# A change to a kernel

A Trainium2 kernel in raw Bass. Each change is traced through the code before it is run; then its result is given, and at the end why.

## The inputs

From the reference program:

~~~python
kernel_name = 'mk_xattn_ffn_d1_seqx_r4_268c5f'
~~~

The reference program's inputs, by name, type and shape:

~~~text
x: float32 [2, 1024, 256]
ctx_1024: float32 [2, 77, 256]
mask_BxSxS2_bk1: bool [2, 1024, 77]
L0_xattn_Wq: float32 [256, 1024]
L0_xattn_Wk: float32 [256, 1024]
L0_xattn_Wv: float32 [256, 1024]
L0_xattn_Wo: float32 [1024, 256]
L0_xattn_bo: float32 [256]
L0_ffn_w1: float32 [8, 704, 256]
L0_ffn_w2: float32 [8, 256, 704]
L0_ffn_w3: float32 [8, 704, 256]
L0_ffn_new_w1: float32 [1, 704, 256]
L0_ffn_new_w2: float32 [1, 256, 704]
L0_ffn_new_w3: float32 [1, 704, 256]
L0_ffn_gate_weight: float32 [8, 256]
L0_ffn_new_gate_weight: float32 [1, 256]
L0_ffn_gate_bias: float32 [1]
~~~

## The kernel

This version passes the check below. Parts that the changes do not touch are left out, as marked.

~~~python
from contextlib import ExitStack
import itertools
import numpy as np
import concourse.bass as bass
from concourse import mybir
F32, F16, BF16 = mybir.dt.float32, mybir.dt.float16, mybir.dt.bfloat16
I32, U32, U8 = mybir.dt.int32, mybir.dt.uint32, mybir.dt.uint8
ALU = mybir.AluOpType
ACT = mybir.ActivationFunctionType
AX = mybir.AxisListType
P = 128
B, N, D = 2, 1024, 256
T = B * N
J = 77
# ... lines 15 to 21 left out
KD = D // P
E9 = 9
HID = 704
HC = 6
HB = 2 * HID // P
HCUT = HID // P * P
NT = T // P
# ... lines 29 to 31 left out
W13C = KD * 2 * HID
WC = W13C + HC * D
# ... lines 34 to 39 left out
QC = WC // 4
# ... lines 41 to 47 left out
def at_least(eng, sem, n):
    if n > 0:
        eng.wait_ge(sem, n)
def build(nc, x, ctxT, mask, wq, wk, wv, wo, bo, wt, gate, gbias, consts, out):
    with ExitStack() as ctx:
        def sb(name, shape, dt):
            return ctx.enter_context(nc.sbuf_tensor(name, shape, dt))
        def sem(name):
            return ctx.enter_context(nc.semaphore(name))
        def sems(name, n):
            return [sem(f"{name}{k}") for k in range(n)]
        acc = out
        xn2_rows = nc.dram_tensor("xn2_rows", [TR, D], F32, kind="Internal").ap()
        w_all = sb("w_all", [P, E9 * 2 * WC], F16)
# ... lines 62 to 65 left out
        iota16 = sb("iota16", [P, P], F16)
        bo_b = sb("bo_b", [P, D], F32)
        gb_b = sb("gb_b", [P, E9], F32)
        gate_sb = sb("gate_sb", [P, KD, E9], F32)
# ... lines 70 to 80 left out
        stage = sb("stage", [P, SLOTS, QC], F32)
        WORK = 37328
        work = sb("work", [P, WORK], mybir.dt.uint8)
        ps = ctx.enter_context(nc.psum_tensor("ps", [P, 8, 512], F32))
        def view(base, off, shape, dt):
            n = int(np.prod(shape)) * mybir.dt.size(dt)
            v = base[:, off:off + n].bitcast(dt)
            names = "abcd"[:len(shape)]
            if len(shape) > 1:
                v = v.rearrange(f"p ({' '.join(names)}) -> p {' '.join(names)}", **dict(zip(names[1:], shape[1:])))
            return v, off + n
        LATE = EARLY * 2 * WC
        late = w_all[:, LATE:]
        def lview(off, shape, dt):
            n = int(np.prod(shape)) * mybir.dt.size(dt)
            v = late[:, off // 2:(off + n) // 2].bitcast(dt)
            names = "abcd"[:len(shape)]
            if len(shape) > 1:
                v = v.rearrange(f"p ({' '.join(names)}) -> p {' '.join(names)}", **dict(zip(names[1:], shape[1:])))
            return v, off + n
        A_BLK, M_BLK, B_BLK = KD * HJ, TPB * J, NCH * D
        BLOCK = 2 * A_BLK + M_BLK + B_BLK
        blocks = late[:, 0:B * BLOCK].rearrange("p (b n) -> p b n", b=B)
        a_hi, a_lo = (blocks[:, :, s * A_BLK:(s + 1) * A_BLK].rearrange("p b (k n) -> p k b n", k=KD) for s in range(2))
        maskb = late.bitcast(BF16)[:, 0:B * BLOCK].rearrange("p (b n) -> p b n", b=B)[:, :, 2 * A_BLK:2 * A_BLK + M_BLK]
        maskb = maskb.rearrange("p b (i j) -> p b i j", j=J)
# ... lines 107 to 117 stand in the diff
        assert o <= v1_end, (o, v1_end)
        o = 0
        ebuf1, o = view(work, o, [HJP], F32)
        mask32, _ = view(work, o, [NT * J // 4], U32)
        mask8 = mask32.bitcast(U8).rearrange("p (i j) -> p i j", j=J)
        pt_h, o = view(work, o, [NCH, P], F16)
        pt_l, o = view(work, o, [NCH, P], F16)
        b_lo, o = view(work, o, [B, NCH, D], F16)
        xrb, o = view(work, o, [2, D], F32)
        x1b, o = view(work, o, [2, D], F32)
        xn2b, o = view(work, o, [2, D], F32)
        xn2t, o = view(work, o, [KD, P], F32)
        ROUTE = o
        xbuf, o = view(work, o, [2, D], F32)
        xnb, o = view(work, o, [2, D], F32)
        ROUTE_MID = o
        ebuf0, o = view(work, o, [HJP], F32)
        ROUTE_END = o
        mx, o = view(work, o, [2, HEADS], F32)
        rs, o = view(work, o, [2, HEADS], F32)
        rr, o = view(work, o, [2, HEADS], F32)
        st6, o = view(work, o, [2, 6], F32)
        mv2, o = view(work, o, [2, 2], F32)
        ve2, o = view(work, o, [2, 1], F32)
        rstd2, o = view(work, o, [2, 1], F32)
        assert o <= WORK, o
        ebuf = [ebuf0, ebuf1]
        o = 0
        xg, o = view(work, o, [2, D], F32)
        xs, o = view(work, o, [2, 2 * D], F16)
        xt, o = view(work, o, [2, 2 * KD, P], F16)
        sg, o = view(work, o, [2, HID], F32)
        hs, o = view(work, o, [2, HB * P], F16)
        ht, o = view(work, o, [2, HB, P], F16)
        yb, o = view(work, o, [2, D], F32)
        V2 = 2 * NT * 3 // 4
        vhot2b, o = view(work, o, [2 * NT - V2, P], F16)
        assert o <= ROUTE, o
# ... lines 156 to 162 left out
        vhot2a, o = sview(o, [V2, P], F16)
        u2, o = sview(o, [2, NT, 3, NF2], F16)
        assert o <= SLOTS * QC * 4, o
        pro = w_all[:, 2 * WC:LATE]
# ... lines 167 to 174 left out
        wq_sb, o = pview(o, [INNER // P, D], F32)
        wk_sb, o = pview(o, [KD, INNER], F32)
        wv_sb, o = pview(o, [KD, INNER], F32)
        wo_sb, o = pview(o, [INNER // P, D], F32)
        ctx_sb, o = pview(o, [KD, B * J], F32)
        kt, o = pview(o, [PAIRS, B * J], F32)
        vz, o = pview(o, [3, B, HJP], F32)
        assert o <= 5 * 2 * WC * 2, o
# ... lines 183 to 185 left out
        assert 4 * NT + 12 + NF <= P
        x_all = w_all[:, 0:NT * D * 2].bitcast(F32).rearrange("p (i d) -> p i d", d=D)
        R = {}
        o = ROUTE
        for name, shape, dt in [
# ... lines 191 to 195 left out
            ("val", [2, 2, NT], F16), ("pad", [NF2], F32), ("cws", [NF2], F32),
            ("ef", [NF2], F32), ("u1", [2, K1, 3, NF1], F16),
        ]:
            if name == "sel":
                assert o <= ROUTE_MID, (o, ROUTE_MID)
            if name == "slot":
                R["ecmp"], _ = view(work, o, [NF2, E9], F32)
            if name == "u1":
                R["ueq2"], o2 = view(work, o, [2, NT, NF2], F16)
            R[name], o = view(work, o, shape, dt)
# ... lines 206 to 208 left out
        assert max(o, o2) <= ROUTE_END, (o, o2, ROUTE_END)
        con_in, bc_in, ctx_in, mask_in = (sem(n) for n in ("con_in", "bc_in", "ctx_in", "mask_in"))
        wk_in, wq_in, wv_in = sems("wk_in", 3), sems("wq_in", 4), sems("wv_in", 2)
        wo_in, xall_in, half_mm, bo_in = sems("wo_in", 2), sems("xall_in", 3), sem("half_mm"), sem("bo_in")
        setup = sem("setup")
        cpy = sem("cpy")
        mask_ok = sem("mask_ok")
        stats1, stat1_ok, rstd1 = sem("stats1"), sem("stat1_ok"), sem("rstd1")
        vz_ok, kv_mm, k_ok = (sem(n) for n in ("vz_ok", "kv_mm", "k_ok"))
        v_half = sems("v_half", 2)
        a_mm, a_hi_ok, a_lo_ok = sem("a_mm"), sem("a_hi_ok"), sem("a_lo_ok")
        b_mm, b_hi_ok, b_lo_ok = sem("b_mm"), sem("b_hi_ok"), sem("b_lo_ok")
        w_in = sems("w_in", SLOTS)
        w_sc_ok, w_hi_ok, w_lo_ok = sem("w_sc_ok"), sem("w_hi_ok"), sem("w_lo_ok")
        x_in, xr_in = sems("x_in", 2), sems("xr_in", 2)
        x1_out, xn2_out, xn2_late = sems("x1_out", 2), sems("xn2_out", 2), sems("xn2_late", 2)
        xn_ok, xt_mm, xh_ok, xl_ok, sc_mm = (sem(n) for n in ("xn_ok", "xt_mm", "xh_ok", "xl_ok", "sc_mm"))
        max_ok, sub_ok, exp_ok, sum_ok, rec_ok, norm_ok = (sem(n) for n in (
            "max_ok", "sub_ok", "exp_ok", "sum_ok", "rec_ok", "norm_ok"))
        pt_mm, ph_ok, pl_ok, out_mm, xb_ok, x1_ok = (sem(n) for n in ("pt_mm", "ph_ok", "pl_ok", "out_mm", "xb_ok", "x1_ok"))
        st_ok, mv_ok, ve_ok, rstd_ok, xn2_ok = (sem(n) for n in ("st_ok", "mv_ok", "ve_ok", "rstd_ok", "xn2_ok"))
        xn2t_mm, xn2t_ok, gate_mm, lg_ok = (sem(n) for n in ("xn2t_mm", "xn2t_ok", "gate_mm", "lg_ok"))
# ... lines 231 to 236 stand in the diff
        zero_ok, zero_out, clear = sem("zero_ok"), sem("zero_out"), sem("clear")
        g_in, s_out = sems("g_in", 2), sems("s_out", 2)
        fxh_ok, fxl_ok, w13_mm, silu_ok, h_ok = (sem(n) for n in (
            "fxh_ok", "fxl_ok", "w13_mm", "silu_ok", "h_ok"))
        hh_ok, hl_ok, w2_mm, y_ok = (sem(n) for n in ("hh_ok", "hl_ok", "w2_mm", "y_ok"))
        xt_in, ht_in = sems("xt_in", 2), sems("ht_in", 2)
        end_mm, endh_ok, endl_ok = sem("end_mm"), sem("endh_ok"), sem("endl_ok")
        xv = x.rearrange("(i p) d -> i p d", p=P)
        LAG_OUT, LAG_X1, LAG_XN2, LAG_G = 2, 3, 4, 5
# ... lines 246 to 253 stand in the diff
        Y_BANKS, END_BANKS, T_END = (7, 4), (5, 6), NF - 1
        end_lo = xt[:, T_END % 2, 0, :]
        def onf(s, lag):
            return 0 <= s - lag < NF
        def turned(eng, t):
            n = t // 2 + (t % 2)
            if t >= 0 and n > 0:
                eng.wait_ge(xt_in[t % 2], 16 * n)
        W_LAST = W_STEP + 2 * EARLY - W_PRE // 2 + 1
        def on_w(n):
            return W_STEP <= n < W_LAST
        def w_at(n):
            return W_PRE + 2 * (n - W_STEP)
        def w_place(c):
# ... lines 268 to 272 left out
        def w_chunk(c, plane):
            q = w_place(c)
            off = (q // 4) * 2 * WC + plane * WC + (q % 4) * QC
            return w_all[:, off:off + QC]
        def stored(eng, i):
            if i < 0:
                return
            if i < K1:
                eng.wait_ge(xn2_out[i % 2], 16 * (i // 2 + 1))
            else:
                eng.wait_ge(xn2_late[i % 2], 16 * ((i - K1) // 2 + 1))
# ... lines 284 to 308 left out
        def _(sp):
            half = INNER // 2
            sp.dma_start(ctx_sb, ctxT.rearrange("(k p) j -> p k j", p=P)).then_inc(ctx_in, 16)
            for g in range(3):
                cols = slice(K_CUTS[g] * P, K_CUTS[g + 1] * P)
                sp.dma_start(wk_sb[:, :, cols], wk[:, cols].rearrange("(k p) n -> p k n", p=P)).then_inc(wk_in[g], 16)
            x_tiles = x.rearrange("(i p) d -> p i d", p=P)
            def load_x_all(g):
                i0, i1 = X_CUTS[g], X_CUTS[g + 1]
                sp.dma_start(x_all[:, i0:i1], x_tiles[:, i0:i1]).then_inc(xall_in[g], 16)
            def load_wv(g):
                sp.dma_start(wv_sb[:, :, g * half:(g + 1) * half],
                             wv[:, g * half:(g + 1) * half].rearrange("(k p) n -> p k n", p=P)).then_inc(wv_in[g], 16)
            for g in range(4):
                sp.dma_start(wq_sb[:, 2 * g:2 * g + 2],
                             wq[2 * g * P:2 * (g + 1) * P].rearrange("(m p) n -> p m n", p=P)).then_inc(wq_in[g], 16)
                if g == 0:
                    sp.wait_ge(wk_in[1], 16)
                    load_x_all(0)
                if g == 1:
                    sp.dma_start(con[:], consts).then_inc(con_in, 16)
                    load_wv(0)
            load_wv(1)
            sp.dma_start(mask32, mask).then_inc(mask_in, 16)
            load_x_all(1)
            sp.dma_start(bo_b[:], bo.partition_broadcast(P)).then_inc(bo_in, 16)
            for g in range(2):
                sp.dma_start(wo_sb[:, 4 * g:4 * g + 4],
                             wo[g * half:(g + 1) * half].rearrange("(m p) n -> p m n", p=P)).then_inc(wo_in[g], 16)
            def load_w(c):
                at_least(sp, w_lo_ok, c - SLOTS + 1)
                q = w_place(c)
                sp.dma_start(stage[:, c % SLOTS, :], wt[q // 4, :, q % 4 * QC:(q % 4 + 1) * QC]).then_inc(w_in[c % SLOTS], 16)
            for c in range(W_PRE - 1):
                load_w(c)
            load_x_all(2)
            sp.wait_ge(zero_ok, 1)
            zero = xn2t.rearrange("p k t -> p (k t)")
            for rows in (slice(T, T + P), slice(T + P, TR)):
                sp.dma_start(acc[rows, :], zero).then_inc(zero_out, 16)
                sp.dma_start(xn2_rows[rows, :], zero).then_inc(zero_out, 16)
            sp.dma_start(gb_b[:], gbias.partition_broadcast(P)).then_inc(bc_in, 16)
            sp.dma_start(gate_sb[:], gate.rearrange("(k p) e -> p k e", p=P)).then_inc(bc_in, 16)
            def load_x(i):
                at_least(sp, xn_ok, i - 1)
                sp.dma_start(xbuf[:, i % 2], xv[i]).then_inc(x_in[i % 2], 16)
            def load_xr(i):
                at_least(sp, x1_ok, i - 1)
                sp.dma_start(xrb[:, i % 2], xv[i]).then_inc(xr_in[i % 2], 16)
            def store_x1(i):
                sp.wait_ge(x1_ok, i + 1)
                sp.dma_start(acc[i * P:(i + 1) * P, :], x1b[:, i % 2]).then_inc(x1_out[i % 2], 16)
            def store_xn2(i):
# ... lines 362 to 368 stand in the diff
                    load_x(n + 2)
                if on(n, LAG_X1 + 1):
                    store_x1(n - LAG_X1 - 1)
                if on(n, LAG_G):
                    store_xn2(n - LAG_G)
                if n == NT:
                    load_w(4 * E9 - 3)
                if on(n, 1):
                    load_xr(n - 1)
                if n == 1:
                    load_w(W_PRE - 1)
                if W_STEP <= n + 1 < W_LAST:
                    load_w(w_at(n + 1))
                    load_w(w_at(n + 1) + 1)
                if n == NT - 2:
# ... lines 384 to 394 left out
            def turn_hidden(t):
                if t == T_END:
                    return
                at_least(sp, w2_mm, t - 1)
                sp.wait_ge(hl_ok, t + 1)
                sp.dma_start_transpose(out=ht[:, t % 2], in_=hs[:, t % 2]).then_inc(ht_in[t % 2], 16)
            def turn_tokens(t):
                at_least(sp, w13_mm, 4 * (t - 1))
                sp.wait_ge(fxl_ok, t)
                sp.dma_start_transpose(out=xt[:, t % 2], in_=xs[:, t % 2]).then_inc(xt_in[t % 2], 16)
            def fstep(n):
                if n == -1:
                    sp.wait_ge(out_mm, NT)
                if n == 1:
                    sp.wait_ge(x1_ok, NT)
                    for k in range(2):
                        sp.wait_ge(x1_out[k], 16 * NT // 2)
# ... lines 412 to 422 left out
            for k in range(2):
                sp.wait_ge(s_out[k], 16 * (NF // 2))
        @block.tensor
        def _(pe):
            def head_values(w, m, bank):
                for k in range(KD):
                    mm = pe.matmul(ps[:, bank, 0:B * J], w[:, k, m * P:(m + 1) * P], ctx_sb[:, k, :],
                                   start=(k == 0), stop=(k == KD - 1))
                mm.then_inc(kv_mm, 1)
            def key_side(m):
# ... lines 433 to 435 left out
                for k in range(KD):
                    for r in range(2):
                        rows = slice(r * DH, (r + 1) * DH)
                        mm = pe.matmul(ps[:, A_BANKS[2 * (m % 2) + r], k * B * J:(k + 1) * B * J],
                                       wq_sb[rows, m, k * P:(k + 1) * P], kt[rows, m, :], start=(k == 0),
                                       stop=(k == KD - 1), skip_group_check=True)
                        if k == KD - 1:
# ... lines 443 to 459 left out
            def make_b(g):
# ... lines 461 to 468 left out
                assert len(even) == len(odd)
# ... lines 470 to 480 left out
                        for b in range(B):
                            mm = pe.matmul(b_bank(0)[0:J, b], con[:, C_ID:C_ID + J], bo_b[:], start=False, stop=(b == B - 1),
                                           skip_group_check=True)
                        mm.then_inc(b_mm, 1)
                if rest:
                    pe.wait_ge(half_mm, 2)
                    for i in range(len(rest)):
                        mm = b_product(*rest[i], stop=(i == len(rest) - 1))
                    mm.then_inc(b_mm, 1)
            def warm(n, bank):
                for _ in range(n):
                    pe.matmul(ps[:, bank, 0:P], onesb[:], onesb[:], start=True, stop=True)
            pe.wait_ge(cpy, 1)
            warm(WARM, WARM_BANK)
# ... lines 495 to 508 stand in the diff
                    w = nh * J
                    dst = ps[:, c, 0:w]
                    pe.matmul(dst.rearrange("p (h j) -> p h j", j=J), idb[:],
                              maskb[:, b, i % TPB].unsqueeze(1).to_broadcast([P, nh, J]), start=True, stop=False)
                    for k in range(KD):
                        for lhs, rhs in ((x_h, a_hi), (x_l, a_hi), (x_h, a_lo)):
                            mm = pe.matmul(dst, lhs[:, par, k, :], rhs[:, k, b, h0 * J:h0 * J + w], start=False,
                                           stop=(k == KD - 1 and rhs is a_lo))
                    mm.then_inc(sc_mm, 1)
                    h0 += nh
            def prob_turn(i):
                pe.wait_ge(norm_ok, i + 1)
                for g, c0 in enumerate((0, 4, 8)):
                    at_least(pe, ph_ok, 3 * i + g - 2)
# ... lines 523 to 529 left out
            def project(i):
                b = i // TPB
                at_least(pe, x1_ok, i)
                for c in range(NCH):
                    if i == NT - 1 and c == G_AT:
                        gate_turn(NT - 3)
                    if i == NT - 1 and c == X0_AT:
                        warm(WARM_X0, WARM_LATE)
                        first_turn()
                        eids[0] = expert(0)
                    if c % 4 == 0:
                        pe.wait_ge(pl_ok, 3 * i + c // 4 + 1)
                    for n, (lhs, rhs) in enumerate(((pt_h, b_hi), (pt_l, b_hi), (pt_h, b_lo))):
                        mm = pe.matmul(ps[:, 6, 0:D], lhs[:, c, :], rhs[:, b, c, :],
                                       start=(c == 0 and n == 0), stop=(c == NCH - 1 and n == 2))
                mm.then_inc(out_mm, 1)
# ... lines 546 to 553 stand in the diff
            def gate_logits(i):
                pe.wait_ge(xn2t_ok, i + 1)
                for k in range(KD):
                    mm = pe.matmul(ps[:, 7, D:D + E9], xn2t[:, k, :], gate_sb[:, k, :],
                                   start=(k == 0), stop=(k == KD - 1))
                mm.then_inc(gate_mm, 1)
            def ranks(ph):
                n = K1 if ph == 0 else NT
                pe.wait_ge(s16_ok, ph + 1)
                at_least(pe, tab_ok, ph)
                s16 = R["s16a"] if ph == 0 else R["s16b"]
                rank = ps[:, RANK_BANK[ph], 0:(n + 1) * E9]
                pe.matmul(rank, trib[:], s16.rearrange("p i e -> p (i e)"), start=True, stop=False, skip_group_check=True)
                for i in range(n):
                    mm = pe.matmul(rank[:, (i + 1) * E9:].rearrange("p (i e) -> p i e", e=E9), onesb[:],
# ... lines 569 to 585 left out
                for q in range(2 * NT):
                    pe.wait_ge(v2_ok, q // 8 + 1)
                    hot = vhot2a[:, q, :] if q < V2 else vhot2b[:, q - V2, :]
                    mm = pe.matmul(ps[:, ID_BANK[1], 0:3 * NF2], hot, u2[:, q // NT, q % NT].rearrange("p v t -> p (v t)"),
                                   start=(q == 0), stop=(q == 2 * NT - 1))
                mm.then_inc(map_mm, 1)
            def step(n):
                if n == LAG_OUT:
                    pe.wait_ge(b_lo_ok, NCH - 2)
                if n == NT - 1:
                    gate_turn(n - LAG_G)
                if on(n, LAG_OUT):
                    prob_turn(n - LAG_OUT)
                if n in (0, 1):
                    scores(n)
# ... lines 601 to 608 stand in the diff
                    scores(n)
                if n == LAG_G:
                    pe.wait_ge(bc_in, 32)
                if n == NT - 1:
                    gate_logits(n - LAG_G)
                elif on(n, LAG_G):
                    gate_turn(n - LAG_G)
                if on(n, LAG_OUT):
                    project(n - LAG_OUT)
                if on(n, LAG_G) and n != NT - 1:
                    gate_logits(n - LAG_G)
            def first_turn():
                pe.wait_ge(g_in[0], 16)
                pe.wait_ge(pl_ok, 3 * NT)
                for k in range(KD):
# ... lines 624 to 637 left out
            def drain():
                prob_turn(NT - 2)
                gate_turn(NT - LAG_G)
                ranks(0)
                project(NT - 2)
                gate_logits(NT - LAG_G)
                prob_turn(NT - 1)
                gate_turn(NT + 1 - LAG_G)
# ... lines 646 to 648 left out
                gate_logits(NT + 1 - LAG_G)
# ... lines 650 to 663 left out
            norm_turn(0)
# ... lines 665 to 677 left out
            def up(t, wbase, midway):
# ... lines 679 to 683 left out
                for c in range(4):
# ... lines 685 to 688 left out
                    for k in range(KD):
                        for n, (block, pl) in enumerate(((k, 0), (KD + k, 0), (k, 1))):
                            off = pl * WC + k * 2 * HID + c * half
                            mm = pe.matmul(ps[:, c, 0:half], xt[:, t % 2, block, :], weights(wbase + off, half),
                                           start=(k == 0 and n == 0), stop=(k == KD - 1 and n == 2))
# ... lines 694 to 696 left out
            def down(t, wbase):
# ... lines 698 to 703 left out
                for c in range(HC):
# ... lines 705 to 707 left out
                    for n, (block, pl) in enumerate(terms):
                        lhs = end_lo if block is None else ht[:, t % 2, block, :]
                        mm = pe.matmul(ps[:, Y_BANKS[t % 2], 0:D], lhs, weights(wbase + (pl * WC + W13C + c * D), D),
# ... lines 711 to 718 left out
            for s in range(NF + 2):
                if s < NF:
                    if s < 8:
                        pe.wait_ge(w_lo_ok, eids[s] * 4 + 4)
                    elif s == 8:
                        pe.wait_ge(w_lo_ok, 4 * E9)
                    up(s, eids[s] * (2 * WC), lambda: between(s))
# ... lines 726 to 729 left out
                if s == 2:
                    pe.wait_ge(lg_ok, NT)
# ... lines 732 to 735 left out
                if s >= 2:
                    down(s - 2, eids.pop(s - 2) * (2 * WC))
# ... lines 738 to 740 left out
        def _(act):
            def a_high(h):
                act.wait_ge(a_mm, h + 1)
                act.activation(a_hi[:, :, :, head_col(h):head_col(h) + J],
                               ps[:, A_BANKS[h % 4], 0:KD * B * J].rearrange("p (k b j) -> p k b j", k=KD, b=B),
                               ACT.Copy).then_inc(a_hi_ok, 1)
            def v_even(m):
                rows, j0 = slice(0, DH), head_col(2 * m)
                act.wait_ge(kv_mm, PAIRS + m + 1)
                act.activation(vz[rows, m % 3, :, j0:j0 + J],
                               ps[rows, V_BANKS[m % 3], 0:B * J].rearrange("p (b j) -> p b j", b=B),
                               ACT.Copy).then_inc(v_half[0], 1)
            def k_copy(m):
                act.wait_ge(kv_mm, m + 1)
                act.activation(kt[:, m, :], ps[:, K_BANKS[m % 4], 0:B * J], ACT.Copy).then_inc(k_ok, 1)
            def b_high(g):
                act.wait_ge(b_mm, 2 * g + 2)
                for k in (2 * g, 2 * g + 1):
# ... lines 759 to 769 stand in the diff
                act.wait_ge(w_sc_ok, c + 1)
                act.activation(w_chunk(c, 0), stage[:, c % SLOTS, :], ACT.Copy).then_inc(w_hi_ok, 1)
            def w_direct(c):
                act.wait_ge(w_in[c % SLOTS], c // SLOTS * 16 + 16)
                act.activation(w_chunk(c, 0), stage[:, c % SLOTS, :], ACT.Copy, scale=SP_W).then_inc(w_hi_ok, 1)
            def x_high(i):
                act.wait_ge(xt_mm, i + 1)
                at_least(act, sc_mm, 3 * (i - 1))
                act.activation(x_h[:, i % 2], ps[:, 7, 0:D].rearrange("p (k t) -> p k t", k=KD), ACT.Copy).then_inc(xh_ok, 1)
            def normalise2(i):
                act.wait_ge(rstd_ok, i + 1)
                stored(act, i - 2)
                at_least(act, xn2t_mm, i - 1)
                act.activation(xn2b[:, i % 2], x1b[:, i % 2], ACT.Identity, bias=nmr2[:, i % 2:i % 2 + 1],
                               scale=rstd2[:, i % 2]).then_inc(xn2_ok, 1)
# ... lines 785 to 787 left out
            def p_high(i):
                at_least(act, out_mm, i)
                for g, (c0, c1) in enumerate(((0, 4), (4, 8), (8, 10))):
                    act.wait_ge(pt_mm, 3 * i + g + 1)
                    act.activation(pt_h[:, c0:c1, :], ps[:, 3 + g, 0:(c1 - c0) * P].rearrange("p (c t) -> p c t", t=P),
                                   ACT.Copy, scale=SP_P).then_inc(ph_ok, 1)
            def gate_copy(i):
                act.wait_ge(xn2t_mm, i + 1)
                at_least(act, gate_mm, i)
                act.activation(xn2t, ps[:, 7, 0:D].rearrange("p (k t) -> p k t", k=KD), ACT.Copy).then_inc(xn2t_ok, 1)
            def sigmoids(i0, i1):
                act.wait_ge(top_ok, i1)
                act.activation(R["sgm"][:, :, i0:i1], top_val[:, 2 * i0:2 * i1].rearrange("p (i k) -> p k i", k=2),
                               ACT.Sigmoid).then_inc(sig_ok, 1)
            def step(n):
                if n == 0:
                    w_high(0)
                    x_high(1)
                    b_high(0)
                    w_high(1)
                    exp(0)
                    normalise(2)
                    b_high(1)
                    b_high(2)
                    return
                if n == 1:
                    w_high(2)
# ... lines 815 to 828 stand in the diff
                    act.wait_ge(b_mm, NCH)
                if n == W_STEP + (4 * EARLY - 4 - W_PRE) // 2:
                    act.wait_ge(stat1_ok, len(S_CUTS) - 1)
                if n == NT - 1:
                    gate_copy(n - LAG_G)
                if on_w(n):
                    w_high(w_at(n))
                    w_high(w_at(n) + 1)
                if n == LAG_G:
                    act.wait_ge(zero_out, 64)
                if on(n, LAG_G) and n != NT - 1:
                    gate_copy(n - LAG_G)
                if on(n, -2):
                    normalise(n + 2)
                if n == NT - 1:
# ... lines 844 to 849 stand in the diff
                               ACT.Copy).then_inc(x0h_ok, 1)
            def key_pair(m):
                a_high(2 * m)
                a_high(2 * m + 1)
            for m in range(5):
                k_copy(m)
            for m in range(3):
                key_pair(m)
                k_copy(m + 5)
            key_pair(3)
            act.wait_ge(vz_ok, 1)
            v_even(0)
            v_even(1)
            normalise(0)
            key_pair(4)
            v_even(2)
            normalise(1)
            x_high(0)
# ... lines 868 to 875 left out
            gate_copy(NT - LAG_G)
# ... lines 877 to 880 left out
            gate_copy(NT + 1 - LAG_G)
# ... lines 882 to 885 left out
            def fx_high(t):
                turned(act, t - 2)
                act.wait_ge(g_in[t % 2], (t // 2) * 16 + 16)
                act.activation(xs[:, t % 2, 0:D], xg[:, t % 2], ACT.Copy).then_inc(fxh_ok, 1)
# ... lines 890 to 895 left out
            def h_high(t):
                at_least(act, ht_in[t % 2], (t // 2) * 16)
                act.wait_ge(h_ok, 2 * t + 2)
                act.activation(hs[:, t % 2, 0:HID], sg[:, t % 2], ACT.Copy).then_inc(hh_ok, 1)
            def end_high(g):
                act.wait_ge(end_mm, g + 1)
                src = ps[:, END_BANKS[g], :].rearrange("p (c t) -> p c t", t=P)
                if g == 0:
                    act.activation(ht[:, T_END % 2, 0:4, :], src, ACT.Copy).then_inc(endh_ok, 1)
                else:
                    act.activation(ht[:, T_END % 2, 4, :], src[:, 0, :], ACT.Copy).then_inc(endh_ok, 1)
                    act.activation(ht[0:P // 2, T_END % 2, 5, :], src[0:P // 2, 1, :], ACT.Copy).then_inc(endh_ok, 1)
            def weigh(t):
                act.wait_ge(w2_mm, t + 1)
                at_least(act, s_out[t % 2], (t // 2) * 16)
                act.activation(yb[:, t % 2], ps[:, Y_BANKS[t % 2], 0:D], ACT.Copy, scale=cw_all[:, t:t + 1]).then_inc(y_ok, 1)
# ... lines 912 to 950 left out
        def _(dve):
# ... lines 952 to 962 left out
            def b_low(g):
                for k in (2 * g, 2 * g + 1):
                    c = B_CHUNKS[k]
                    dve.wait_ge(b_hi_ok, k + 1)
                    dve.scalar_tensor_tensor(out=b_lo[:, :, c, :], in0=b_bank(k), scalar=SP_B, in1=b_hi[:, :, c, :],
                                             op0=ALU.mult, op1=ALU.subtract).then_inc(b_lo_ok, 1)
# ... lines 969 to 976 left out
            def a_low(m):
                for h in (2 * m, 2 * m + 1):
                    dve.wait_ge(a_hi_ok, h + 1)
                    src = ps[:, A_BANKS[h % 4], 0:KD * B * J].rearrange("p (k b j) -> p k b j", k=KD, b=B)
                    cols = slice(head_col(h), head_col(h) + J)
                    dve.tensor_tensor(a_lo[:, :, :, cols], src, a_hi[:, :, :, cols], ALU.subtract).then_inc(a_lo_ok, 1)
            def x_low(i):
                dve.wait_ge(xh_ok, i + 1)
                dve.tensor_tensor(x_l[:, i % 2], ps[:, 7, 0:D].rearrange("p (k t) -> p k t", k=KD), x_h[:, i % 2],
                                  ALU.subtract).then_inc(xl_ok, 1)
# ... lines 987 to 991 left out
            def maxima(i):
                for c, (h0, nh, src) in enumerate(score_banks()):
                    dve.wait_ge(sc_mm, 3 * i + (c + 1))
                    dve.tensor_reduce(mx[:, i % 2, h0:h0 + nh], src, AX.X, ALU.max).then_inc(max_ok, 1)
            def shift(i):
                at_least(dve, pt_mm, 3 * (i - 1))
                for c, (h0, nh, src) in enumerate(score_banks()):
                    dve.wait_ge(max_ok, 3 * i + (c + 1))
                    dve.tensor_tensor(ebuf[i % 2][:, h0 * J:(h0 + nh) * J].rearrange("p (h j) -> p h j", j=J), src,
                                      mx[:, i % 2, h0:h0 + nh].unsqueeze(2).to_broadcast([P, nh, J]),
                                      ALU.subtract).then_inc(sub_ok, 1)
# ... lines 1003 to 1009 left out
            def p_low(i):
                for g, (c0, c1) in enumerate(((0, 4), (4, 8), (8, 10))):
                    dve.wait_ge(ph_ok, 3 * i + g + 1)
                    dve.scalar_tensor_tensor(out=pt_l[:, c0:c1, :],
                                             in0=ps[:, 3 + g, 0:(c1 - c0) * P].rearrange("p (c t) -> p c t", t=P),
                                             scalar=SP_P, in1=pt_h[:, c0:c1, :], op0=ALU.mult,
                                             op1=ALU.subtract).then_inc(pl_ok, 1)
            def residual(i):
# ... lines 1018 to 1021 left out
                dve.scalar_tensor_tensor(out=x1b[:, i % 2], in0=ps[:, 6, 0:D], scalar=1.0 / (SP_P * SP_B),
# ... lines 1023 to 1031 left out
            def normalise2(i):
# ... lines 1033 to 1035 left out
                dve.tensor_scalar(xn2b[:, i % 2], x1b[:, i % 2], mv2[:, i % 2, 0:1], rstd2[:, i % 2], ALU.subtract,
                                  ALU.mult).then_inc(xn2_ok, 1)
            def logits(i):
                dve.wait_ge(gate_mm, i + 1)
                dve.tensor_tensor(lg[:, i, :], ps[:, 7, D:D + E9], gb_b[:], ALU.add).then_inc(lg_ok, 1)
            def pick(i):
                val, idx = top_val[:, 2 * i:2 * i + 8], top_idx[:, 2 * i:2 * i + 8]
                dve.wait_ge(lg_ok, i + 1)
# ... lines 1044 to 1049 left out
            def w_rest(c):
                dve.wait_ge(w_lo_ok, c)
                dve.wait_ge(w_hi_ok, c + 1)
                dve.scalar_tensor_tensor(out=w_chunk(c, 1), in0=stage[:, c % SLOTS, :], scalar=SP_W, in1=w_chunk(c, 0),
                                         op0=ALU.mult, op1=ALU.subtract).then_inc(w_lo_ok, 1)
# ... lines 1055 to 1135 left out
            def shares(ph):
# ... lines 1137 to 1145 left out
                link(dve.tensor_tensor(v2, cwv, v1, ALU.subtract))
# ... lines 1147 to 1153 left out
            def second_counts():
                rank = rank_of(1)
                dve.wait_ge(rank_mm, 2)
                link(dve.tensor_tensor(r["g128"], r["lim"], r["first"], ALU.subtract))
                link(dve.tensor_tensor(r["cnt"], rank[:, NT, :], r["g128"], ALU.subtract))
                tiles_of(dve.tensor_scalar(r["cnti"], r["cnt"], float(P - 1), None, ALU.add))
                link(dve.scalar_tensor_tensor(out=r["first"], in0=r["cex"], scalar=float(P), in1=r["g128"], op0=ALU.mult,
                                              op1=ALU.subtract))
# ... lines 1162 to 1165 left out
                link(dve.scalar_tensor_tensor(out=r["slot"], in0=r["far"], scalar=FAR, in1=r["slot"], op0=ALU.mult,
                                              op1=ALU.add))
                places(NT)
            def second_rows(g):
                hot = vhot2a[:, 8 * g:8 * g + 8, :] if 8 * g < V2 else vhot2b[:, 8 * g - V2:8 * g + 8 - V2, :]
                row_hot(hot, r["pi"].rearrange("p k i -> p (k i)")[:, 8 * g:8 * g + 8], 8).then_inc(v2_ok, 1)
            def step(n):
                if n == 2:
                    b_low(4)
                if on(n, 1):
                    sums(n - 1)
                if n == 1:
                    b_low(1)
                    b_low(2)
                    dve.wait_ge(xall_in[2], 16)
# ... lines 1181 to 1188 stand in the diff
                    maxima(n)
                if on(n, LAG_X1):
                    stats(n - LAG_X1)
                if on(n, 0):
                    shift(n)
                if on(n, LAG_X1):
                    aggregate(n - LAG_X1)
                if n in (0, 1):
                    x_low(n + 1)
                if n == 0:
                    b_low(0)
                if n == 1:
                    b_low(3)
                    stats1_of(6, 8)
                    aggregate1(2)
                    dve.wait_ge(bc_in, 32)
                for g in (3, 4):
                    if n in (4 * g - 9, 4 * g - 8):
                        stats1_of(4 * g + 2 * (n - 4 * g + 9) - 4, 4 * g + 2 * (n - 4 * g + 9) - 2)
                    if n == 4 * g - 8:
                        aggregate1(g)
                if on(n, LAG_G):
                    logits(n - LAG_G)
                    pick(n - LAG_G)
            def first_low():
                dve.wait_ge(x0h_ok, 1)
# ... lines 1215 to 1221 stand in the diff
                sums(NT - 1)
                residual(NT - 3)
                p_low(NT - 2)
                stats(NT - 3)
                aggregate(NT - 3)
                first_slots()
                logits(NT - LAG_G)
                first_rows()
                residual(NT - 2)
                first_index()
                p_low(NT - 1)
                ids_of(0)
                normalise2(NT - 3)
                logits(NT + 1 - LAG_G)
                stats(NT - 2)
# ... lines 1237 to 1253 left out
            x_low(0)
# ... lines 1255 to 1268 left out
            def fx_low(t):
                dve.wait_ge(fxh_ok, t)
                dve.tensor_tensor(xs[:, t % 2, D:2 * D], xg[:, t % 2], xs[:, t % 2, 0:D], ALU.subtract).then_inc(fxl_ok, 1)
# ... lines 1272 to 1278 left out
            def h_low(t):
                dve.wait_ge(hh_ok, t + 1)
                dve.tensor_tensor(hs[:, t % 2, HID:HC * P], sg[:, t % 2, HCUT:HID], hs[:, t % 2, HCUT:HID], ALU.subtract)
                dve.tensor_tensor(hs[:, t % 2, HC * P:HB * P], sg[:, t % 2, 0:HCUT], hs[:, t % 2, 0:HCUT],
                                  ALU.subtract).then_inc(hl_ok, 1)
            def end_low(g):
                src = ps[:, END_BANKS[g], :].rearrange("p (c t) -> p c t", t=P)
                hi = ht[:, T_END % 2]
                if g == 0:
# ... lines 1288 to 1291 left out
                    dve.tensor_tensor(hi[:, HC:HC + 4, :], src, hi[:, 0:4, :], ALU.subtract).then_inc(endl_ok, 1)
                else:
                    dve.wait_ge(endh_ok, 3)
                    dve.tensor_tensor(hi[:, HC + 4, :], src[:, 0, :], hi[:, 4, :], ALU.subtract)
                    dve.tensor_tensor(end_lo[0:P // 2, :], src[0:P // 2, 1, :], hi[0:P // 2, 5, :], ALU.subtract).then_inc(endl_ok, 1)
            def fstep(n):
# ... lines 1298 to 1351 left out
                if n == 0:
                    first_values()
                    logits(NT - 2)
                    pick(NT - LAG_G)
                if n == 1:
                    pick(NT + 1 - LAG_G)
# ... lines 1358 to 1368 left out
        def _(pool):
# ... lines 1370 to 1389 left out
            def w_low(c):
                pool.wait_ge(w_hi_ok, c + 1)
                pool.tensor_tensor(w_chunk(c, 1), stage[:, c % SLOTS, :], w_chunk(c, 0), ALU.subtract).then_inc(w_lo_ok, 1)
# ... lines 1393 to 1395 left out
                pool.tensor_tensor(e3, e3, rr[:, i % 2].unsqueeze(2).to_broadcast([P, HEADS, J]), ALU.mult).then_inc(norm_ok, 1)
            def rstd(i):
                pool.wait_ge(mv_ok, i + 1)
                late = i >= N2_ACT
                pool.tensor_tensor(ve2[:, i % 2], mv2[:, i % 2, 1:2], eps[:], ALU.add).then_inc(ve_ok, 1)
                if not late:
                    at_least(pool, xn2_ok, i - 1)
                    pool.tensor_scalar(nmr2[:, i % 2:i % 2 + 1], mv2[:, i % 2, 0:1], -1.0, None, ALU.mult).then_inc(nm_ok, 1)
                pool.wait_ge(ve_ok, i + 1)
                mm = pool.tensor_tensor(rstd2[:, i % 2], ve2[:, i % 2], mhalf[:, 0:1], ALU.pow)
                if late:
                    mm.then_inc(rstd_ok, 1)
                else:
                    mm.then_inc(pow_ok, 1)
                    pool.wait_ge(pow_ok, i + 1)
# ... lines 1411 to 1416 stand in the diff
                if n == 0:
                    w_low(0)
                    w_low(1)
                if on(n, 1):
                    norm(n - 1)
                if n == 1:
                    w_low(2)
                    rstd_first(2)
                    w_low(W_PRE - 1)
                if n in (5, 9):
                    rstd_first(n // 4 + 2)
                if on_w(n):
                    w_low(w_at(n))
                if n == NT - 1:
# ... lines 1431 to 1436 stand in the diff
            pool.wait_ge(zero_out, 64)
            pool.wait_ge(pt_mm, 3 * NT)
            stored(pool, K1 - 2)
            stored(pool, K1 - 1)
            def gather(t):
                at_least(pool, g_in[t % 2], (t // 2) * 16)
                if t == 2:
                    pool.wait_ge(x0_mm, 1)
                at_least(pool, fxl_ok, t - 2)
                pool.indirect_dma_start(out=xg[:, t % 2], out_offset=None, in_=xn2_rows[0:K1 * P, :] if t < NF1 else xn2_rows,
                                        in_offset=bass.IndirectOffsetOnAxis(ap=idx_all[:, t:t + 1], axis=0)
                                        ).then_inc(g_in[t % 2], 16)
            def held_by(t):
                if t < 3 or t == NF1 or t >= NF:
                    return None
# ... lines 1452 to 1495 left out
def kernel(**inputs):
# ... lines 1497 to 1502 left out
    w13 = np.concatenate([w1, w3], axis=1).reshape(E9, 2 * HID, KD, P).transpose(0, 3, 2, 1).reshape(E9, P, W13C)
    w2t = np.concatenate([w2.transpose(0, 2, 1), w2.transpose(0, 2, 1)[:, HCUT:HID]], axis=1)
    w2t = w2t.reshape(E9, HC, P, D).transpose(0, 2, 1, 3).reshape(E9, P, HC * D)
    arrays = {
        "x": a["x"].reshape(T, D),
        "ctxT": a["ctx_1024"].reshape(B * J, D).T,
        "mask": np.ascontiguousarray(a["mask_BxSxS2_bk1"].reshape(NT, P, J).transpose(1, 0, 2)).reshape(P, NT * J).view(np.uint32),
# ... lines 1510 to 1525 left out
    out = nc.dram_tensor("out_rows", (TR, D), F32, kind="ExternalOutput").ap()
    build(nc, *args, out)
    r = run_bass_kernel_spmd(nc, [ins], core_ids=[0])
    return r.results[0]["out_rows"][:T].reshape(B, N, D)
~~~

## The check

Each version is built for the chip and then run in the instruction-level simulator with its race detector on. The run must end, and the outputs must be finite and agree with the reference within bounds. A version can fail by a data race, a semaphore race, a deadlock, NaN or inf, wrong values, a read of memory that it has not written, or a refusal by the build. The simulator fills memory that was never written with NaN and refuses most reads of bytes that still belong to an earlier tile. The race detector takes semaphore waits and drains, with what follows from them, as order. Queue order serves between TensorE's matmuls and transposes, except in the row-tile case below; on another engine it does not order a compute instruction's write after an earlier compute instruction's read, whatever the distance. It also counts as data races, when nothing orders them, two engines on one PSUM bank and 32-partition quadrant, reads included; two matmuls from different row tiles of one tiling mode into one bank and quadrant; and two Pool instructions in which different Q7 cores both read or both write the same 16 partitions, the cores being counted from each operand's start partition. A wait on an engine's compute instruction covers its earlier compute instructions. Most reads of SBUF or PSUM bytes last written under another tensor's name are refused, padding included.

## Change 1, to the kernel above

~~~diff
--- before.py
+++ after.py
@@ -107,11 +107,13 @@
         b_hi = blocks[:, :, 2 * A_BLK + M_BLK:].rearrange("p b (c d) -> p b c d", d=D)
         o = B * BLOCK * 2
         assert BLOCK >= WC + 3 * QC and B * BLOCK <= 3 * WC + 3 * QC and 3 * WC <= BLOCK + 2 * A_BLK + M_BLK
-        x_h, o = lview(o, [2, KD, P], F16)
-        x_l, o = lview(o, [2, KD, P], F16)
+        x_hl, o = lview(o, [2, 2 * KD, P], F16)
+        x_h, x_l = x_hl[:, :, 0:KD], x_hl[:, :, KD:2 * KD]
         v1_end = 2 * (2 * WC + 3 * QC)
         assert v1_end <= 2 * (BLOCK + 2 * A_BLK + M_BLK)
         assert o <= (E9 - EARLY) * 2 * WC * 2, o
+        xn16, o = lview(2 * (3 * WC), [2, 2 * D], F16)
+        assert o <= 2 * (3 * WC + 3 * QC) and 2 * (3 * WC) >= v1_end
         o = 2 * WC * 2
         vhot1, o = lview(o, [2 * K1, P], F16)
         ueq1, o = lview(o, [2, K1, NF1], F16)
@@ -231,6 +233,7 @@
         rt, nm_ok, pow_ok = sem("rt"), sem("nm_ok"), sem("pow_ok")
         N2_ACT = NT - 3
         cut_ok, max8_ok = sem("cut_ok"), sem("max8_ok")
+        nh_ok, nl_ok, nt_in = sem("nh_ok"), sem("nl_ok"), sems("nt_in", 2)
         x0_mm, x0h_ok, x0l_ok = sem("x0_mm"), sem("x0h_ok"), sem("x0l_ok")
         s16_ok, rank_mm, top_ok, sig_ok, v1_ok, u1_ok, v2_ok, map_mm, idx_ok, eid_ok, tab_ok, held_ok = (sem(n) for n in (
             "s16_ok", "rank_mm", "top_ok", "sig_ok", "v1_ok", "u1_ok", "v2_ok", "map_mm", "idx_ok", "eid_ok", "tab_ok", "held_ok"))
@@ -246,8 +249,12 @@
         W_STEP = 2
         W_PRE = 4
         WARM, WARM_IDS, WARM_OUT, WARM_X0 = 30, 30, 16, 10
+        X_PE = 3
         def on(s, lag):
             return 0 <= s - lag < NT
+        def x_turned(eng, i):
+            if i >= X_PE:
+                eng.wait_ge(nt_in[i % 2], 16 * ((i - 1) // 2))
         def cap(n):
             return min(n, NT)
         F_FIRST, F_LAST = -3, NF + 5
@@ -362,7 +369,13 @@
                 sp.wait_ge(xn2_ok, i + 1)
                 landed = xn2_out[i % 2] if i < K1 else xn2_late[i % 2]
                 sp.dma_start(xn2_rows[i * P:(i + 1) * P, :], xn2b[:, i % 2]).then_inc(landed, 16)
+            def turn_x(i):
+                sp.wait_ge(nl_ok, i - X_PE + 1)
+                sp.wait_ge(sc_mm, 3 * (i - 1))
+                sp.dma_start_transpose(out=x_hl[:, i % 2], in_=xn16[:, i % 2]).then_inc(nt_in[i % 2], 16)
             def step(n):
+                if on(n, -1) and n + 1 >= X_PE:
+                    turn_x(n + 1)
                 if n == NT - 1:
                     load_w(4 * EARLY + 3)
                 if on(n, -2) and n >= 0:
@@ -495,14 +508,14 @@
             pe.wait_ge(ctx_in, 16)
             def norm_turn(i):
                 pe.wait_ge(xn_ok, i + 1)
-                at_least(pe, lg_ok, i - 1 - LAG_G)
                 at_least(pe, xl_ok, i)
                 for k in range(KD):
                     mm = pe.transpose(ps[:, 7, k * P:(k + 1) * P], xnb[:, i % 2, k * P:(k + 1) * P], con[:, C_ID:C_ID + P])
                 mm.then_inc(xt_mm, 1)
             def scores(i):
                 par, b = i % 2, i // TPB
-                pe.wait_ge(xl_ok, i + 1)
+                pe.wait_ge(xl_ok, min(i + 1, X_PE))
+                x_turned(pe, i)
                 h0 = 0
                 for c, nh in enumerate(SC_H):
                     at_least(pe, sub_ok, 3 * i + (c - 2))
@@ -546,8 +559,7 @@
             def gate_turn(i):
                 pe.wait_ge(xn2_ok, i + 1)
                 at_least(pe, lg_ok, i)
-                pe.wait_ge(xl_ok, cap(i + LAG_G + 2))
-                pe.wait_ge(xh_ok, cap(i + LAG_G + 2))
+                pe.wait_ge(xl_ok, X_PE)
                 for k in range(KD):
                     mm = pe.transpose(ps[:, 7, k * P:(k + 1) * P], xn2b[:, i % 2, k * P:(k + 1) * P], con[:, C_ID:C_ID + P])
                 mm.then_inc(xn2t_mm, 1)
@@ -601,8 +613,6 @@
                     norm_turn(n + 1)
                     for g in range(3 * n, 3 + 2 * n):
                         make_b(g)
-                elif on(n, -1):
-                    norm_turn(n + 1)
                 if n == LAG_OUT:
                     pe.wait_ge(b_lo_ok, NCH)
                 if on(n, 0) and n not in (0, 1):
@@ -759,11 +769,17 @@
                     act.activation(b_hi[:, :, B_CHUNKS[k], :], b_bank(k), ACT.Copy, scale=SP_B).then_inc(b_hi_ok, 1)
             def normalise(i):
                 at_least(act, x_in[i % 2], (i // 2) * 16)
-                at_least(act, xt_mm, i - 1)
+                at_least(act, xt_mm, min(i - 1, X_PE))
+                at_least(act, nl_ok, i - 1 - X_PE)
                 act.wait_ge(rstd1, 4 * sum(i >= c for c in S_CUTS[:-1]))
                 src = x_all[:, i] if i < 2 else xbuf[:, i % 2]
                 act.activation(xnb[:, i % 2], src, ACT.Identity, bias=nmr_all[:, i:i + 1],
                                scale=rstd_all[:, i:i + 1]).then_inc(xn_ok, 1)
+            def norm_high(i):
+                act.wait_ge(xn_ok, i + 1)
+                if i - 2 >= X_PE:
+                    x_turned(act, i - 2)
+                act.activation(xn16[:, i % 2, 0:D], xnb[:, i % 2], ACT.Copy).then_inc(nh_ok, 1)
             def w_high(c):
                 act.wait_ge(w_in[c % SLOTS], c // SLOTS * 16 + 16)
                 act.activation(stage[:, c % SLOTS, :], stage[:, c % SLOTS, :], ACT.Copy, scale=SP_W).then_inc(w_sc_ok, 1)
@@ -815,14 +831,13 @@
                     x_high(2)
                     normalise(3)
                     w_high(W_PRE - 1)
+                    norm_high(3)
                     b_high(3)
                     exp(1)
                     b_high(4)
                     return
                 if on(n, LAG_OUT):
                     p_high(n - LAG_OUT)
-                if on(n, -1):
-                    x_high(n + 1)
                 if on(n, LAG_XN2):
                     normalise2(n - LAG_XN2)
                 if n == W_STEP:
@@ -844,6 +859,8 @@
                     w_high(4 * EARLY + 2)
                 if on(n, 0):
                     exp(n)
+                if on(n, -2):
+                    norm_high(n + 2)
             def first_high():
                 act.wait_ge(x0_mm, 1)
                 act.activation(xt[:, 0, 0:KD, :], ps[:, X0_BANK, 0:D].rearrange("p (k t) -> p k t", k=KD),
@@ -1181,8 +1198,6 @@
                     stats1_of(4, 6)
                 if on(n, LAG_OUT):
                     p_low(n - LAG_OUT)
-                if on(n, -1) and n not in (0, 1):
-                    x_low(n + 1)
                 if on(n, LAG_X1):
                     residual(n - LAG_X1)
                 if on(n, 0):
@@ -1215,7 +1230,7 @@
                 dve.tensor_tensor(xt[:, 0, KD:2 * KD, :], ps[:, X0_BANK, 0:D].rearrange("p (k t) -> p k t", k=KD),
                                   xt[:, 0, 0:KD, :], ALU.subtract).then_inc(x0l_ok, 1)
             def drain():
-                dve.wait_ge(xt_mm, NT)
+                dve.wait_ge(nl_ok, NT - X_PE)
                 dve.memset(r["s16a"][:, K1, :], 0.0)
                 dve.memset(r["s16b"][:, NT, :], 0.0)
                 experts_of(0)
@@ -1411,6 +1426,10 @@
                     pool.wait_ge(nm_ok, i + 1)
                     nm = nmr2[:, i % 2:i % 2 + 1]
                     pool.tensor_tensor(nm, nm, rstd2[:, i % 2], ALU.mult).then_inc(rstd_ok, 1)
+            def norm_low(i):
+                pool.wait_ge(nh_ok, i - X_PE + 1)
+                pool.tensor_tensor(xn16[:, i % 2, D:2 * D], xnb[:, i % 2], xn16[:, i % 2, 0:D],
+                                   ALU.subtract).then_inc(nl_ok, 1)
             def step(n):
                 if on_w(n - 1):
                     w_low(w_at(n - 1) + 1)
@@ -1431,6 +1450,8 @@
                     w_low(4 * EARLY + 2)
                 if on(n, LAG_X1):
                     rstd(n - LAG_X1)
+                if on(n, -2) and n + 2 >= X_PE:
+                    norm_low(n + 2)
             for n in range(NT + 1):
                 step(n)
             pool.wait_ge(idx_ok, 1)
~~~

### Trace

1. Hunks in order.
 - Views: `x_hl` merges `x_h` and `x_l`. A new `xn16` [2, 512] F16 is placed at byte `2 * (3 * WC)` of `late`.
 - Semaphores `nh_ok`, `nl_ok`, `nt_in[2]`; `X_PE = 3`; helper `x_turned`.
 - SP: `turn_x` does a DMA transpose of `xn16` into `x_hl`.
 - PE: `norm_turn` loses an `lg_ok` wait, `scores` waits on `nt_in`, `gate_turn` waits `xl_ok >= 3`, and the per-step `norm_turn` is removed.
 - ACT: `normalise` waits are changed, `norm_high` is added, and `x_high` is removed after tile 2.
 - DVE: `x_low` is removed after tile 2, and `drain` waits `nl_ok`.
 - Pool: `norm_low` is added.

2. Counts on `nt_in`. Tiles 3 to 15 are turned. `x_turned(i)` waits `16 * ((i - 1) // 2)`: tile 3 gives 16 on slot 1, tile 4 gives 16 on slot 0, tile 5 gives 32 on slot 1, tile 15 gives 112 on slot 1. Odd tiles 3..15 are seven transposes, 7 * 16 = 112. Even tiles 4..14 are six, and tile 14 waits 96. They agree. Could two transposes in flight share one semaphore? The next one on a slot needs `nl_ok` for tile i, whose `norm_high(i)` waits `x_turned(act, i - 2)`, so the former one is complete.

3. Reuse of `xnb`. `normalise(5)` overwrites tile 3's slot and waits `nl_ok >= 5 - 1 - 3 = 1`, which is tile 3's Pool read. That Pool read waited `nh_ok`, so ACT's read is covered as well. `normalise(4)` waits `xt_mm >= 3`, which is tile 2's PE transpose. `normalise(15)` waits `nl_ok >= 11`, tile 13. All hold.

4. Reuse of `x_hl`. `turn_x(3)` waits `sc_mm >= 6`, so scores 0 and 1 are finished with slot 1. `turn_x(15)` waits 42, through scores(13). This closes.

5. Could the queues lock? `turn_x(n + 1)` at SP step n needs `norm_low(n + 1)` from Pool step n-1, and `norm_high(n + 1)` from ACT step n-1, behind `exp(n - 1)`. That needs scores(n-1), whose transpose was issued at SP step n-2. The x tile for n+1 was loaded at SP step n-1. Tile 3: `norm_high(3)` is in ACT's n == 1 branch before the `return`, and Pool runs `norm_low(3)` at n = 1. Each edge points to an earlier step, so no cycle appears among the printed lines.

6. PSUM bank 7. `norm_turn` now runs only for tiles 0 to 2. `gate_turn` waits `xl_ok >= 3`, after DVE's last read of the x transposes, and `lg_ok >= i` for the gate's own. `xl_ok` 3 follows `xh_ok` 3 through `x_low`. This is ordered.

7. Legality of the new operands. `xn16[:, i % 2]` is [128, 512] two-byte, and the output is [128, 4, 128], the same shapes as `xs` into `xt` in `turn_tokens`. The Trainium skill's DMA page asks for HWDGE, a 2-byte dtype, an SBUF destination and 32-byte alignment. Offset 26112 is a multiple of 32. All the transposes are issued from SP, hence one stream. Pool touches only SBUF.

8. Who else owns the bytes of `xn16`? `WC = W13C + HC * D` = 2*2*704 + 6*256 = 4352, and `QC` = 1088. `lview` takes bytes and indexes `late[:, off // 2:...]`, so `xn16` covers F16 elements 13056 to 14080 of `late`. `blocks = late[:, 0:B * BLOCK]` starts at element 0. The printed assert `BLOCK >= WC + 3 * QC` gives BLOCK >= 7616, so the blocks reach at least element 15232. `xn16` therefore lies wholly inside `blocks`, whatever the omitted constants are.

9. Which members? Take `HJ` as 16 heads * 77 = 1232 and `NCH` = 10 (the printed groups end at chunk 10 and there are 8 pairs). Then `A_BLK` = 2464, `M_BLK` = 616, `B_BLK` = 2560, `BLOCK` = 8104. The kept asserts agree: 16208 <= 16320, and 13056 <= 13648. Batch 1's block starts at 8104, `maskb` is 13032 to 13648, and `b_hi` is 13648 to 16208. Slot 0 of `xn16` (13056 to 13568) covers mask columns 24 to 536. Slot 1 (13568 to 14080) covers the last mask columns, `b_hi` chunk 0 and part of chunk 1. The new assert tests only `v1_end` and `3 * WC + 3 * QC`, neither of which excludes `blocks`, so the build does not object.

10. Are those members live? `scores(i)` multiplies `maskb[:, b, i % TPB]` with b = 1 for i = 8..15, and `project(i)` reads `b_hi[:, 1, c]` for the same tiles. Both are read long after `norm_high(3)` at ACT step 1. So the data are live and are overwritten: from tile 8 on, the mask added to the scores is mostly bits of normalised x, and part of B is replaced.

11. Is any of it ordered? For i = 9 PE reads mask tile 1, elements 13109 to 13186. ACT's `norm_high(10)`, at its step 8 after `exp(8)`, writes 13056 to 13312. `scores(9)` waits `nt_in[1]` for tile 9 and `sub_ok` up to 27, and neither follows `norm_high(10)`. In the other direction, `norm_high(10)` waits `xn_ok >= 11` and `nt_in[0]` for tile 8; its ACT predecessors reach only tile 8's scores. Nothing orders this PE read against the ACT write.

12. An earlier pair. `norm_high(3)` writes 13568 to 13824, partly in `b_hi` chunk 0 of batch 1. `b_high` writes both batches of every chunk, and DVE's `b_low` reads `b_hi[:, :, c, :]`. The order in `B_CHUNKS` is left out. If chunk 0 belongs to groups 0 to 2, its `b_low` read is unordered: ACT's `x_high(2)` waits `xt_mm` 3, which leads to `x_low(1)`, and that precedes `b_low(0)` on DVE; no `b_lo_ok` wait is printed before `norm_high(3)`. If it belongs to group 3 or 4, `b_high` instead overwrites `xn16` right after `norm_high(3)`, while Pool's `norm_low(3)` and SP's transpose read it with no order against that write. Either placement races.

13. The `drain` wait: `nl_ok >= 13` matches 13 increments and covers the `xnb` readers before the route tables reuse that area. This is sound.

14. Weighing. The semaphore counts and the new handshakes hold. The fault is the placement of `xn16` over live `maskb` and `b_hi` of batch 1. It brings unordered accesses between ACT, Pool, SP's DMA, DVE and PE from the first attention steps on, and also spoils the values of the second batch. All are views of `w_all`, so a refusal by tensor name is not expected. The race detector should report during the run, before any comparison of outputs. The forecast is a data race, with wrong values as the runner-up.

Verdict before the run: it fails with a data race (chance of passing: 4 in 100).

### Result

The version failed with a data race.

~~~text
RaceCondition: Single-core race (core 0)
WRITE(w_all) without proper synchronization with prior op READ(w_all) which is PE instruction #648, but this WRITE is only synchronized with PE instructions through #605.
Prior Instruction I-1429 :  PE Matmult wait:S[sub_ok]>=25 out=[dt.float32@ps_set:[[4096, 128], [1, 462]]] in=[dt.bfloat16@w_all_set+74037:[[78336, 128], [0, 6], [1, 77]], dt.bfloat16@idb_set:[[128, 128], [1, 128]]] start_tensor_calc=True stop_tensor_calc=False tile_size=(128, 128) tile_position=(0, 0) 
Current Instruction I-11779 : ACT Activation wait:S[nt_in0]>=48 out=[dt.float16@w_all_set+73984:[[78336, 128], [1, 256]]] in=[dt.float32@work_set+7424:[[9332, 128], [1, 256]], 0, 1, 0] func=ActivationFunctionType.Copy  update:S[nh_ok]++1
~~~

## Trying a fix

Step 11 found this pair: ACT's write at `w_all` 73984, `nt_in0` at 48, is `norm_high(10)`; PE's bf16 read at 74037, `sub_ok` at 25, is `maskb` in `scores(9)`. `xn16` needs dead bytes: `xbuf` slots match its size, if `load_x` waits for `turn_x`.

~~~diff
--- before.py
+++ after.py
@@ -113,6 +113,4 @@
         assert v1_end <= 2 * (BLOCK + 2 * A_BLK + M_BLK)
         assert o <= (E9 - EARLY) * 2 * WC * 2, o
-        xn16, o = lview(2 * (3 * WC), [2, 2 * D], F16)
-        assert o <= 2 * (3 * WC + 3 * QC) and 2 * (3 * WC) >= v1_end
         o = 2 * WC * 2
         vhot1, o = lview(o, [2 * K1, P], F16)
@@ -132,4 +130,5 @@
         ROUTE = o
         xbuf, o = view(work, o, [2, D], F32)
+        xn16, _ = view(work, ROUTE, [2, 2 * D], F16)
         xnb, o = view(work, o, [2, D], F32)
         ROUTE_MID = o
@@ -359,4 +358,5 @@
             def load_x(i):
                 at_least(sp, xn_ok, i - 1)
+                x_turned(sp, i - 2)
                 sp.dma_start(xbuf[:, i % 2], xv[i]).then_inc(x_in[i % 2], 16)
             def load_xr(i):
~~~

`norm_high(i)` waits for `normalise(i)`, the slot's last reader, and `load_x(i)` now waits for tile i - 2's transpose, issued one SP step earlier, so no cycle arises. Route tables reuse the bytes after `maxima(15)`, which follows `scores(15)` and its `nt_in` wait. Space and alignment hold. The risks are a left-out earlier writer of the route tables and a race hidden behind this one. Chance of passing: 84 in 100.

The patched version passed the check.

The run confirms that moving `xn16` onto `xbuf`, with the added `load_x` wait, ends the reported race and hides no second one in the simulator; the patched version was not run on a chip. It cures the fault. It gives up an overlap: the load of tile i now waits for the transpose of tile i - 2. The two edits were not tested separately, and the older wait in `norm_high` is now redundant.

## Why change 1 failed

The rule is the check's: a write after another engine's read needs a chain of waits. `norm_high(10)` waits on the transpose of tile 8, which covers PE only through `scores(6)` (`sc_mm` 21), and ACT's earlier `exp(8)` adds tile 8. Before the change no `xn16` wrote there.

A chip would be harmed (not run): `norm_high(4)`, `(6)` and `(8)` overwrite mask data before batch 1 reads it, whatever the timing.

The trace in hindsight. The forecast was right for the right cause. Steps 8 to 11 decided it, and step 11 named the exact pair. Recounts hold: 4352, 1088, 8104, 13032 to 13648, 112, 42.

Step 12's "Either placement races" is not borne out: the seven earlier `norm_high` writes, for tiles 3 to 9, drew no report. That step rested on the left-out `B_CHUNKS` order and on only the printed waits. Step 14's "from the first attention steps on" is not borne out either; the reported pair is tiles 9 and 10.

The message agrees with the sizes assumed in step 9. The overlap with `b_hi` is real arithmetic; the patched version lacks it.

To carry over. When a change places new scratch inside a shared buffer, compute its range against every live view there, not only against the bounds its own assert names, then find the last read of each overlapped member and the waits that order the new write after it.
